# A change to a kernel

A Trainium2 kernel in Tile for eight cores. Each change is traced through the code before it is run; then its result is given, and at the end why.

## The inputs

From the reference program:

~~~python
kernel_name = 'mk_seq_preln_d1_jaxref_r8_a9350a'
~~~

The reference program's inputs, by name, type and shape, before any split over the cores:

~~~text
L0_attn_x: bfloat16 [1, 2048, 128]
L0_attn_Wq: bfloat16 [128, 1024]
L0_attn_bq: bfloat16 [1024]
L0_attn_Wk: bfloat16 [128, 1024]
L0_attn_bk: bfloat16 [1024]
L0_attn_Wv: bfloat16 [128, 1024]
L0_attn_bv: bfloat16 [1024]
L0_attn_Wo: bfloat16 [1024, 128]
L0_attn_bo: bfloat16 [128]
L0_ffn_gate_w: bfloat16 [128, 8]
L0_ffn_w1: bfloat16 [8, 128, 512]
L0_ffn_b1: bfloat16 [8, 512]
L0_ffn_w2: bfloat16 [8, 512, 128]
L0_ffn_b2: bfloat16 [8, 128]
~~~

## The kernel

This version passes the check below.

~~~python
import math
import ml_dtypes
import numpy as np
from concourse import mybir
import concourse.bass as bass
ACT = mybir.ActivationFunctionType
OP = mybir.AluOpType
BF = mybir.dt.bfloat16
F32 = mybir.dt.float32
U32 = mybir.dt.uint32
ENG = mybir.EngineType
GROUPS = [list(range(8))]
ALL = ("core_a", "core_b", "hbm")
def input_shard_spec():
    return {
        "L0_attn_x": (None, ALL, None),
        "L0_ffn_w1": (ALL, None, None),
        "L0_ffn_b1": (ALL, None),
    }
def _tables():
    a = np.arange(2048, dtype=np.float64) * (math.pi / 4096.0)
    cos, tan = np.cos(a), np.tan(a)
    col = np.zeros((8, 128, 6), np.float32)
    row = np.zeros((8, 128, 512), ml_dtypes.bfloat16)
    for r in range(8):
        for t in range(2):
            s = slice(r * 256 + t * 128, r * 256 + t * 128 + 128)
            col[r, :, t] = cos[s]
            col[r, :, 2 + t] = tan[s]
            col[r, :, 4 + t] = 1e-6 / cos[s]
            ratio = 1.0 + tan[s][:, None] * tan[s][None, :]
            row[r, :, 256 + 128 * t:384 + 128 * t] = np.triu(ratio).astype(ml_dtypes.bfloat16)
        row[r, :, 0:256] = tan[r * 256:r * 256 + 256].astype(ml_dtypes.bfloat16)[None, :]
    eye = np.eye(128, dtype=np.float32)
    fold = np.zeros((128, 256), np.float32)
    fold[:, 0:128] = eye - 1.0 / 128.0
    fold[0, 128:256] = 1.0 / 128.0
    return col, row, eye.astype(ml_dtypes.bfloat16), fold.astype(ml_dtypes.bfloat16), eye
def kernel(tc, ins, outs):
    nc = tc.nc
    out = outs[0]
    col_np, row_np, id_np, fold_np, eye_np = _tables()
    col_d = nc.inline_tensor(col_np, name="tab_col")
    row_d = nc.inline_tensor(row_np, name="tab_row")
    id_d = nc.inline_tensor(id_np, name="tab_id")
    fold_d = nc.inline_tensor(fold_np, name="tab_fold")
    eye_d = nc.inline_tensor(eye_np, name="tab_eye")
    order = {ENG.PE, ENG.Activation, ENG.DVE, ENG.Pool, ENG.SP}
    with tc.sbuf_pool(name="sb", bufs=1) as sb, tc.sbuf_pool(name="rot", bufs=4) as rot, \
            tc.psum_pool(name="ps", bufs=1) as psp, tc.manual_schedule(engines=order):
        A0, A1, B0, B1, C0, C1, W0, W1 = range(8)
        gen = [0]
        def bank(b, dtype=F32, shape=None):
            gen[0] += 1
            shape = shape or [128, 1024 if dtype == BF else 512]
            return psp.tile(shape, dtype, name=f"ps{gen[0]}", offset=2048 * b)
        def tl(shape, dtype, name):
            return sb.tile(shape, dtype, name=name)
        def mm(o, lhsT, rhs, start):
            return nc.tensor.matmul(o, lhsT=lhsT, rhs=rhs, start=start, stop=True, skip_group_check=True)
        rc = tl([128, 8, 130], BF, "rc")
        pr_sb = tl([128, 8, 130], BF, "pr_sb")
        w1a = tl([128, 8, 512], BF, "w1a")
        every = [tl([64, 8, 2, 128], BF, f"every{t}") for t in range(2)]
        bkv = tl([128, 512], BF, "bkv")
        nc.gpsimd.memset(bkv[:].bitcast(U32), 0)
        wz = tl([128, 512], BF, "wz")
        nc.vector.memset(wz[:].bitcast(U32), 0)
        mhalf = tl([128, 1], F32, "mhalf")
        nc.vector.memset(mhalf[:], -0.5)
        vcs = [tl([128, 16, 130], BF, f"vcs{t}") for t in range(2)]
        for t in range(2):
            nc.vector.memset(vcs[t][:, :, 64:65], 1.0)
        bp = tl([128, 768], BF, "bp")
        nc.gpsimd.memset(bp[:].bitcast(U32), 0)
        bqp, b1p, b2p = bp[:, 0:128], bp[:, 128:640], bp[:, 640:768]
        pf = tl([128, 8, 130], BF, "pf")
        nc.gpsimd.memset(pf[:, 0, :].bitcast(U32), 0)
        combT = [tl([128, 128], BF, f"combT{t}") for t in range(2)]
        for t in range(2):
            nc.gpsimd.memset(combT[t][:].bitcast(U32), 0)
        def load(eng, shape, dtype, name, src, dst=None):
            t = tl(shape, dtype, name) if dst is None else None
            eng.dma_start(out=t[:] if dst is None else dst, in_=src)
            return t
        x_sb = load(nc.sync, [128, 2, 128], BF, "x_sb", ins["L0_attn_x"][0].rearrange("(t p) d -> p t d", p=128))
        wk = load(nc.scalar, [128, 1024], BF, "wk", ins["L0_attn_Wk"][:, :])
        ident = load(nc.sync, [128, 128], BF, "ident", id_d[:, :])
        load(nc.sync, None, None, None, ins["L0_attn_bk"].ap().rearrange("(a b) -> a b", a=2), bkv[0:2, :])
        wv = load(nc.sync, [128, 1024], BF, "wv", ins["L0_attn_Wv"][:, :])
        pid = nc.scalar.partition_id()
        col = load(nc.scalar, [128, 6], F32, "col", col_d[bass.ds(pid, 1), :, :].squeeze(0))
        bvb = load(nc.sync, [128, 1024], BF, "bvb", ins["L0_attn_bv"][:].unsqueeze(0).broadcast_to((128, 1024)))
        wq = load(nc.sync, [128, 1024], BF, "wq", ins["L0_attn_Wq"][:, :])
        load(nc.sync, None, None, None, ins["L0_attn_bq"].ap().rearrange("(a b) -> a b", a=8), bqp[0:8, :])
        w1o = load(nc.sync, [128, 512], BF, "w1o", ins["L0_ffn_w1"][0])
        load(nc.sync, None, None, None, ins["L0_ffn_b1"][:, :], b1p[0:1, :])
        fold = load(nc.sync, [128, 256], BF, "fold", fold_d[:, :])
        bob = load(nc.sync, [128, 128], BF, "bob", ins["L0_attn_bo"][:].unsqueeze(0).broadcast_to((128, 128)))
        gwb = load(nc.sync, [128, 8], BF, "gwb", ins["L0_ffn_gate_w"][:, :])
        eye = load(nc.sync, [128, 128], F32, "eye", eye_d[:, :])
        load(nc.sync, None, None, None, ins["L0_ffn_b2"][:, :], b2p[0:8, :])
        wo = load(nc.sync, [128, 8, 128], BF, "wo", ins["L0_attn_Wo"].ap().rearrange("(p c) d -> p c d", c=8))
        w2 = tl([128, 8, 4, 128], BF, "w2")
        def load_w2(q):
            s = slice(4 * q, 4 * q + 4)
            nc.sync.dma_start(out=w2[:, s, :, :], in_=ins["L0_ffn_w2"][s].rearrange("e (p c) d -> p e c d", c=4))
        warm = tl([128, 1], F32, "warm")
        nc.scalar.activation(warm[:], mhalf[:], ACT.Gelu)
        row = load(nc.scalar, [128, 512], BF, "row", row_d[bass.ds(pid, 1), :, :].squeeze(0))
        def sel(r, n=128):
            return ident[:, r:r + 1].broadcast_to((128, n))
        dummy = bank(C1)
        for i in range(8):
            mm(dummy[:], wz[:, 0:128], wz[:], True)
        def keep_warm(b, n):
            d = bank(b)
            for i in range(n):
                mm(d[:, 0:256], wz[:, 0:128], wz[:, 0:256], True)
        cc_ctx = tc.collective(replica_groups=GROUPS, sems=5,
                               shared_outs=[rc[:], pr_sb[:], w1a[:], every[0][:], every[1][:]])
        with cc_ctx as cc:
            sem_rc, sem_pr, sem_w1, sem_o0, sem_o1 = cc.sems
            xn = tl([128, 2, 128], BF, "xn")
            xnT = tl([128, 256], BF, "xnT")
            stt = tl([128, 2, 2, 6], F32, "stt")
            mv = tl([128, 2, 2, 2], F32, "mv")
            rs = tl([128, 2, 2], F32, "rs")
            def ln_stats(src, k, t):
                nc.vector.bn_stats(out=stt[:, k, t, :], in_=src)
                nc.vector.bn_aggr(out=mv[:, k, t, :], in_=stt[:, k, t, :])
                nc.vector.tensor_scalar(out=rs[:, k, t:t + 1], in0=mv[:, k, t, 1:2], scalar1=1e-5, scalar2=None, op0=OP.add)
                nc.gpsimd.tensor_tensor(out=rs[:, k, t:t + 1], in0=rs[:, k, t:t + 1], in1=mhalf[:], op=OP.pow)
            def ln_apply(dst, src, k, t):
                nc.vector.tensor_scalar(out=dst, in0=src, scalar1=mv[:, k, t, 0:1], scalar2=rs[:, k, t:t + 1],
                                        op0=OP.subtract, op1=OP.mult)
            for t in range(2):
                ln_stats(x_sb[:, t, :], 0, t)
            kvp = {}
            kvb = {(0, 0, 0): A0, (0, 0, 1): A1, (0, 1, 0): B0, (0, 1, 1): B1,
                   (1, 0, 0): C0, (1, 0, 1): C1, (1, 1, 0): W0, (1, 1, 1): W1}
            def kv_bias(t, kv, h):
                kvp[t, kv, h] = bank(kvb[t, kv, h])
                if kv == 0:
                    mm(kvp[t, kv, h][:], sel(h), bkv[:], True)
            kp = [tl([128, 1024], BF, f"kp{t}") for t in range(2)]
            def vcopy(o, i):
                nc.vector.tensor_copy(out=o, in_=i)
            def kv_mm(t, kv, h):
                ps = kvp[t, kv, h]
                s = slice(512 * h, 512 * h + 512)
                mm(ps[:], xnT[:, 128 * t:128 * t + 128], (wk, wv)[kv][:, s], kv == 1)
                if kv == 0:
                    nc.scalar.activation(kp[t][:, s], ps[:], ACT.Relu, scale=col[:, t:t + 1])
                else:
                    nc.vector.tensor_tensor(out=vcs[t][:, 8 * h:8 * h + 8, 0:64], in0=ps[:].rearrange("p (h d) -> p h d", d=64),
                                            in1=bvb[:, s].rearrange("p (h d) -> p h d", d=64), op=OP.add)
            def v_tan(t, hs=slice(0, 16)):
                nc.vector.tensor_scalar(out=vcs[t][:, hs, 65:130], in0=vcs[t][:, hs, 0:65], scalar1=col[:, 2 + t:3 + t],
                                        scalar2=None, op0=OP.mult)
            def x_tr(t):
                xt = bank((W0, W1)[t], BF)
                nc.tensor.transpose(xt[:, 0:128], xn[:, t, :], ident[:])
                (nc.scalar.copy if t else vcopy)(xnT[:, 128 * t:128 * t + 128], xt[:, 0:128])
            ln_apply(xn[:, 0, :], x_sb[:, 0, :], 0, 0)
            x_tr(0)
            kv_bias(0, 0, 0)
            ln_apply(xn[:, 1, :], x_sb[:, 1, :], 0, 1)
            kv_bias(0, 1, 0)
            kv_mm(0, 1, 0)
            x_tr(1)
            kv_mm(0, 0, 0)
            for t, kv, h in ((0, 1, 1), (0, 0, 1), (1, 1, 0), (1, 0, 0), (1, 1, 1), (1, 0, 1)):
                kv_bias(t, kv, h)
                kv_mm(t, kv, h)
            for h in (0, 8):
                nc.gpsimd.tensor_tensor(out=vcs[0][:, h:h + 8, 65:130], in0=vcs[0][:, h:h + 8, 0:65],
                                        in1=col[:, 2:3].unsqueeze(2).broadcast_to((128, 8, 65)), op=OP.mult)
            v_tan(1, slice(0, 8))
            v_tan(1, slice(8, 16))
            qT = tl([128, 8, 256], BF, "qT")
            qt = tl([128, 8, 256], BF, "qt")
            kT = [tl([128, 8, 128], BF, f"kT{t}") for t in range(2)]
            def q_mm(g, ps):
                for i in range(2):
                    pr = 2 * g + i
                    mm(ps[:, 256 * i:256 * i + 256], bqp, sel(pr, 256), i == 0)
                for i in range(2):
                    pr = 2 * g + i
                    mm(ps[:, 256 * i:256 * i + 256], wq[:, 128 * pr:128 * pr + 128], xnT[:], False)
            def q_act(g, ps):
                s = slice(2 * g, 2 * g + 2)
                nc.scalar.activation(qT[:, s, :], ps[:].rearrange("p (a b) -> p a b", a=2), ACT.Relu)
            def q_tan(eng, g):
                s = slice(2 * g, 2 * g + 2)
                eng.tensor_tensor(out=qt[:, s, :], in0=qT[:, s, :],
                                        in1=row[:, 0:256].unsqueeze(1).broadcast_to((128, 2, 256)), op=OP.mult)
            def k_tr(t, ps):
                for pr in range(8):
                    nc.tensor.transpose(ps[:, 128 * pr:128 * pr + 128], kp[t][:, 128 * pr:128 * pr + 128], ident[:])
            def k_copy(t, ps):
                nc.vector.tensor_copy(out=kT[t][:], in_=ps[:].rearrange("p (a b) -> p a b", a=8))
            st_all = tl([128, 8, 130], BF, "st_all")
            st_0 = tl([128, 8, 130], BF, "st_0")
            def st_mm(t, g, ps, first):
                for i, pr in enumerate(range(2 * g, 2 * g + 2)):
                    for par in range(2):
                        h = 2 * pr + par
                        mm(ps[64 * par:64 * par + 64, i * 130:i * 130 + 130], kp[t][:, 64 * h:64 * h + 64],
                           vcs[t][:, h, :], first and i == 0)
            def st_copy(dst, g, ps, copy):
                copy(dst[:, 2 * g:2 * g + 2, :], ps[:, 0:260].rearrange("p (a f) -> p a f", f=130))
            sbank = [bank(B0), bank(B1), bank(W0), bank(W1)]
            qb = [bank(A0), bank(A1)]
            for t, gs in ((0, (0, 1)), (None, ()), (1, (0, 1)), (0, (2, 3)), (1, (2, 3))):
                for g in gs:
                    st_mm(t, g, sbank[g], t == 0)
                if t == 1:
                    for g in gs:
                        st_copy(st_all, g, sbank[g], nc.scalar.copy if g % 2 else vcopy)
                if t is None:
                    for g in range(2):
                        q_mm(g, qb[g])
                        q_act(g, qb[g])
            inc_rc = cc.remote_dma_broadcast_einops(rc[:], st_all[:], remote_sem=sem_rc, rearrange="R p S f -> S p R f")
            cc.wait_inc(sem_rc, inc_rc, acquire=[rc[:]])
            nc.vector.memset(w2[0:1, 0:4, 0, 0:1], 0.0)
            load_w2(0)
            ktb = bank(C0, BF)
            k_tr(0, ktb)
            k_copy(0, ktb)
            q_tan(nc.gpsimd, 0)
            q_tan(nc.gpsimd, 1)
            qb += [bank(C1), bank(A0)]
            for g in (2, 3):
                q_mm(g, qb[g])
                q_act(g, qb[g])
            q_tan(nc.vector, 2)
            q_tan(nc.gpsimd, 3)
            w1f = tl([128, 512], BF, "w1f")
            o_t = [None, None]
            o_8 = None
            def o_slot(t, pr, par):
                if pr < 7:
                    return o_t[t][:, par, 65 * pr:65 * pr + 65]
                return o_8[:, par, 65 * t:65 * t + 65]
            row_mask = [row[:, 256 + 128 * t:384 + 128 * t] for t in range(2)]
            sms = {}
            def sc_mm(t, quad, ps):
                for i in range(4):
                    pr = 4 * quad + i
                    for par in range(2):
                        r = slice(64 * par, 64 * par + 64)
                        mm(ps[par][:, 128 * i:128 * i + 128], kT[t][r, pr, :], qT[r, pr, 128 * t:128 * t + 128], True)
            raws = {}
            def sc_raw(t, quad, ps, pars=(0, 1)):
                for par in pars:
                    raw = raws[t, quad, par] = rot.tile([128, 4, 128], BF, name="sraw")
                    nc.scalar.copy(raw[:], ps[par][:].rearrange("p (a b) -> p a b", a=4))
            def sc_mul(t, quad, pool=(), pars=(0, 1)):
                for par in pars:
                    sm = sms[t, quad, par] = rot.tile([128, 4, 128], BF, name="smask")
                    (nc.gpsimd if par in pool else nc.vector).tensor_tensor(
                        out=sm[:], in0=raws[t, quad, par][:], in1=row_mask[t].unsqueeze(1).broadcast_to((128, 4, 128)),
                        op=OP.mult)
            def sc_mask(t, quad, ps, pool=(), pars=(0, 1)):
                for par in pars:
                    sc_raw(t, quad, ps, (par,))
                    sc_mul(t, quad, pool, (par,))
            started = set()
            def first(t, pr, par):
                key = (t if pr < 7 else 2, par)
                if key in started:
                    return False
                started.add(key)
                return True
            def intra(t, prs):
                for pr in prs:
                    quad, i = divmod(pr, 4)
                    for par in range(2):
                        mm(o_slot(t, pr, par), sms[t, quad, par][:, i, :], vcs[t][:, 2 * pr + par, 0:65],
                           first(t, pr, par))
            def inter(t, st, prs):
                ts = slice(128 * t, 128 * t + 128)
                for pr in prs:
                    for qq, f in ((qT, 0), (qt, 65)):
                        for par in range(2):
                            r = slice(64 * par, 64 * par + 64)
                            mm(o_slot(t, pr, par), qq[r, pr, ts], st[r, pr, f:f + 65], first(t, pr, par))
            sc0 = [bank(W0), bank(W1)]
            sc_mm(0, 0, sc0)
            sc_raw(0, 0, sc0)
            sc1 = [bank(B0), bank(B1)]
            sc_mm(0, 1, sc1)
            nc.vector.tensor_tensor(out=rc[:, 1:6:2, :], in0=rc[:, 0:5:2, :], in1=rc[:, 1:6:2, :], op=OP.add)
            nc.vector.tensor_tensor(out=pf[:, 3:5, :], in0=rc[:, 1:2, :].broadcast_to((128, 2, 130)), in1=rc[:, 2:4, :], op=OP.add)
            nc.vector.tensor_tensor(out=rc[:, 6, :], in0=rc[:, 5, :], in1=rc[:, 6, :], op=OP.add)
            nc.vector.tensor_copy(out=pf[:, 1:3, :], in_=rc[:, 0:2, :])
            nc.vector.tensor_tensor(out=pf[:, 5:8, :], in0=pf[:, 4:5, :].broadcast_to((128, 3, 130)), in1=rc[:, 4:7, :], op=OP.add)
            nc.vector.memset(w2[0:1, 4:8, 0, 0:1], 0.0)
            load_w2(1)
            inc_pr = cc.remote_dma_broadcast_einops(pr_sb[:], pf[:], remote_sem=sem_pr, rearrange="R p S f -> S p R f")
            cc.wait_inc(sem_pr, inc_pr, acquire=[pr_sb[:]])
            sc_raw(0, 1, sc1)
            sc_mul(0, 0)
            sc_mul(0, 1)
            fb = bank(C1)
            mm(fb[:], fold[:, 0:128], w1o[:], True)
            mm(fb[:], fold[:, 128:256], b1p, False)
            nc.scalar.copy(w1f[:], fb[:])
            inc_w1 = cc.remote_dma_broadcast_einops(w1a[:], w1f[:], remote_sem=sem_w1, repeat="R p f -> S p R f")
            cc.wait_inc(sem_w1, inc_w1, acquire=[w1a[:]])
            ktb = bank(W0, BF)
            k_tr(1, ktb)
            keep_warm(C0, 4)
            o_8 = bank(C0, F32, [128, 2, 512])
            o_t[0] = bank(A0, F32, [128, 2, 512])
            stb = [bank(W1), bank(B0), bank(B1), bank(C1)]
            for g in range(3):
                st_mm(0, g, stb[g], True)
            intra(0, range(4))
            st_mm(0, 3, stb[3], True)
            intra(0, range(4, 8))
            k_copy(1, ktb)
            for g in range(4):
                st_copy(st_0, g, stb[g], vcopy if g % 2 else nc.scalar.copy)
            inter(0, pr_sb, range(8))
            sc0 = [bank(W0), bank(W1)]
            sc_mm(1, 0, sc0)
            o_t[1] = bank(B0, F32, [128, 2, 512])
            xb = tl([128, 2, 128], F32, "xb")
            nc.gpsimd.tensor_tensor(out=xb[:], in0=x_sb[:], in1=bob[:].unsqueeze(1).broadcast_to((128, 2, 128)), op=OP.add)
            gw = tl([128, 8], F32, "gw")
            nc.gpsimd.tensor_copy(out=gw[:], in_=gwb[:])
            o_sb = [tl([128, 8, 2, 64], BF, f"o_sb{t}") for t in range(2)]
            den = [tl([128, 2, 8], F32, f"den{t}") for t in range(2)]
            def o_view(t):
                v = o_t[t][:, :, 0:455].rearrange("p b (a f) -> p b a f", f=65)
                return v, o_8[:, :, 65 * t:65 * t + 65]
            def n_den(t):
                v, v8 = o_view(t)
                e = col[:, 4 + t:5 + t]
                nc.vector.tensor_scalar(out=den[t][:, :, 0:7], in0=v[:, :, :, 64], scalar1=e, scalar2=None, op0=OP.max)
                nc.vector.tensor_scalar(out=den[t][:, :, 7], in0=v8[:, :, 64], scalar1=e, scalar2=None, op0=OP.max)
                nc.vector.reciprocal(den[t][:], den[t][:])
            def n_mul(t, par):
                v, v8 = o_view(t)
                if par < 2:
                    nc.vector.tensor_tensor(out=o_sb[t][:, 0:7, par, :], in0=v[:, par, :, 0:64],
                                            in1=den[t][:, par, 0:7].unsqueeze(2).broadcast_to((128, 7, 64)), op=OP.mult)
                else:
                    nc.vector.tensor_tensor(out=o_sb[t][:, 7, :, :], in0=v8[:, :, 0:64],
                                            in1=den[t][:, :, 7:8].broadcast_to((128, 2, 64)), op=OP.mult)
            def norm(t):
                for par in range(3):
                    n_mul(t, par)
            oT = [tl([128, 8, 128], BF, f"oT{t}") for t in range(2)]
            x2 = tl([128, 2, 128], F32, "x2")
            pb = {}
            def tr_o(t):
                of = o_sb[t][:].rearrange("p a b d -> p (a b d)").rearrange("p (q c) -> p c q", c=8)
                for hf in range(2):
                    pb[t, hf] = bank(((A0, A1), (B0, B1))[t][hf], BF)
                    for c in range(4):
                        nc.tensor.transpose(pb[t, hf][:, 128 * c:128 * c + 128],
                                            of[:, 4 * hf + c, :], ident[:])
            def cp_o(t):
                for hf, copy in enumerate((nc.scalar.copy, vcopy)):
                    copy(oT[t][:, 4 * hf:4 * hf + 4, :], pb[t, hf][:, 0:512].rearrange("p (a b) -> p a b", a=4))
            def wo_mm(t):
                pb[t] = bank((A0, B0)[t])
                for c in range(8):
                    mm(pb[t][:, 0:128], oT[t][:, c, :], wo[:, c, :], c == 0)
            xn2 = tl([128, 2, 128], F32, "xn2")
            xnT2f = tl([128, 256], F32, "xnT2f")
            xnT2 = tl([128, 256], BF, "xnT2")
            top = tl([128, 2, 8], F32, "top")
            df = tl([128, 2, 4], F32, "df")
            comb = tl([128, 2, 8], F32, "comb")
            m12 = tl([128, 2, 2, 8], F32, "m12")
            lgt = tl([128, 2, 8], F32, "lgt")
            lg = {}
            acc0 = tl([128, 2, 128], F32, "acc0")
            def ln2_a(t):
                nc.vector.tensor_tensor(out=x2[:, t, :], in0=pb[t][:, 0:128], in1=xb[:, t, :], op=OP.add)
                ln_stats(x2[:, t, :], 1, t)
            def ln2_b(t):
                ts = slice(128 * t, 128 * t + 128)
                ln_apply(xn2[:, t, :], x2[:, t, :], 1, t)
                tp = bank((A1, B1)[t])
                nc.tensor.transpose(tp[:, 0:128], xn2[:, t, :], eye[:])
                nc.scalar.activation(xnT2[:, ts], tp[:, 0:128], ACT.Copy, bias=1.0)
                nc.scalar.copy(xnT2f[:, ts], tp[:, 0:128])
            def gate_mm(t):
                pb[t] = bank((A0, B0)[t])
                mm(pb[t][:, 0:8], xnT2f[:, 128 * t:128 * t + 128], gw[:], True)
            def gate_a(t):
                lg[t] = lgt[:, t, :]
                nc.scalar.copy(lg[t], pb[t][:, 0:8])
                nc.vector.max(out=top[:, t, :], in_=lg[t])
                nc.vector.tensor_tensor(out=df[:, t, 0:1], in0=top[:, t, 0:1], in1=top[:, t, 1:2], op=OP.subtract)
                nc.scalar.activation(df[:, t, 1:2], df[:, t, 0:1], ACT.Tanh, scale=0.5)
            def gate_b(t):
                nc.vector.tensor_scalar(out=df[:, t, 2:3], in0=df[:, t, 1:2], scalar1=-0.5, scalar2=0.5, op0=OP.mult, op1=OP.add)
                nc.vector.tensor_scalar(out=m12[:, t, 0, :], in0=lg[t], scalar1=top[:, t, 0:1], scalar2=df[:, t, 1:2],
                                        op0=OP.is_equal, op1=OP.mult)
                nc.vector.tensor_scalar(out=m12[:, t, 1, :], in0=lg[t], scalar1=top[:, t, 1:2], scalar2=df[:, t, 2:3],
                                        op0=OP.is_ge, op1=OP.mult)
                nc.vector.tensor_tensor(out=comb[:, t, :], in0=m12[:, t, 0, :], in1=m12[:, t, 1, :], op=OP.add)
            def b2_tr(t):
                pb[t] = bank((A0, B0)[t])
                nc.tensor.transpose(pb[t][0:8, 0:128], comb[:, t, :], eye[:])
                nc.vector.tensor_copy(out=combT[t][0:8, :], in_=pb[t][0:8, 0:128])
            def b2_mm(t):
                pb[t] = bank((A0, B0)[t])
                mm(pb[t][:, 0:128], combT[t][:], b2p, True)
                nc.vector.tensor_tensor(out=acc0[:, t, :], in0=pb[t][:, 0:128], in1=acc[t], op=OP.add)
                acc[t] = acc0[:, t, :]
            hsl = {}
            acc = {0: x2[:, 0, :], 1: x2[:, 1, :]}
            mine = [tl([128, 128], BF, f"mine{t}") for t in range(2)]
            ypl = {}
            def e_h(t, e):
                ps = bank((W0, W1, A1)[(8 * t + e) % 3])
                for c in range(4):
                    mm(ps[:, 128 * c:128 * c + 128], w1a[:, e, c::4], xnT2[:, 128 * t:128 * t + 128], True)
                hs = rot.tile([128, 4, 128], BF, name="hs")
                nc.scalar.activation(hs[:], ps[:].rearrange("p (a b) -> p a b", a=4), ACT.Gelu)
                hsl[t, e] = hs
            def e_y(t, e):
                ps = ypl[t, e] = bank((C0, C1, A0)[(8 * t + e) % 3])
                for c in range(4):
                    mm(ps[:, 0:128], hsl[t, e][:, c, :], w2[:, e, c, :], c == 0)
            def e_acc(t, e):
                nacc = mine[t][:] if e == 7 else rot.tile([128, 128], F32, name="acc")[:]
                nc.vector.scalar_tensor_tensor(out=nacc, in0=ypl[t, e][:, 0:128], scalar=comb[:, t, e:e + 1], in1=acc[t],
                                               op0=OP.mult, op1=OP.add)
                acc[t] = nacc
            n_den(0)
            norm(0)
            sc_mask(1, 0, sc0)
            inter(1, st_0, range(7))
            inter(1, pr_sb, range(7))
            sc1 = [bank(W0), bank(W1)]
            sc_mm(1, 1, sc1)
            tr_o(0)
            cp_o(0)
            intra(1, range(4))
            wo_mm(0)
            keep_warm(A1, 10)
            sc_mask(1, 1, sc1, (), (0,))
            ln2_a(0)
            sc_mask(1, 1, sc1, (), (1,))
            intra(1, range(4, 8))
            inter(1, st_0, [7])
            inter(1, pr_sb, [7])
            ln2_b(0)
            n_den(1)
            n_mul(1, 0)
            n_mul(1, 1)
            n_mul(1, 2)
            e_h(0, 0)
            e_h(0, 1)
            gate_mm(0)
            gate_a(0)
            tr_o(1)
            cp_o(1)
            e_h(0, 2)
            e_y(0, 0)
            gate_b(0)
            wo_mm(1)
            ln2_a(1)
            e_h(0, 3)
            e_y(0, 1)
            e_acc(0, 0)
            e_h(0, 4)
            e_y(0, 2)
            e_acc(0, 1)
            e_h(0, 5)
            e_y(0, 3)
            e_h(0, 6)
            ln2_b(1)
            e_acc(0, 2)
            e_acc(0, 3)
            e_y(0, 4)
            e_h(0, 7)
            e_y(0, 5)
            e_acc(0, 4)
            gate_mm(1)
            gate_a(1)
            e_h(1, 0)
            e_acc(0, 5)
            e_y(0, 6)
            gate_b(1)
            e_acc(0, 6)
            e_h(1, 1)
            e_y(0, 7)
            b2_tr(0)
            b2_mm(0)
            e_acc(0, 7)
            def send(t, sem):
                inc = cc.remote_dma_broadcast_einops(every[t][:], mine[t][:], remote_sem=sem,
                                                     repeat="R (p b) d -> S p R b d", sizes={"b": 2})
                cc.wait_inc(sem, inc, acquire=[every[t][:]])
                nc.sync.dma_start(out=out[0].rearrange("(r t p b) d -> t p r (b d)", r=8, t=2, b=2)[t],
                                  in_=every[t][:].rearrange("p r b d -> p r (b d)"))
            send(0, sem_o0)
            for e in range(8):
                if e < 6:
                    e_h(1, e + 2)
                e_y(1, e)
                e_acc(1, e)
                if e == 1:
                    b2_tr(1)
                    b2_mm(1)
            send(1, sem_o1)
~~~

## The check

Each version is built for the chip and then run in the instruction-level simulator with its race detector on. The run must end, and the outputs must be finite and agree with the reference within bounds. A version can fail by a data race, a semaphore race, a deadlock, NaN or inf, wrong values, a read of memory that it has not written, or a refusal by the build. The simulator fills memory that was never written with NaN and refuses most reads of bytes that still belong to an earlier tile. Tile gives a tile its slot at its first write; tiles of one tag take their slots in the order in which the code first writes them, while other ready work may be reordered; a deadlock over slots is found when the kernel is built. The race detector takes semaphore waits and drains, with what follows from them, as order. Queue order serves between TensorE's matmuls and transposes, except in the row-tile case below; on another engine it does not order a compute instruction's write after an earlier compute instruction's read, whatever the distance. It also counts as data races, when nothing orders them, two engines on one PSUM bank and 32-partition quadrant, reads included; two matmuls from different row tiles of one tiling mode into one bank and quadrant; and two Pool instructions in which different Q7 cores both read or both write the same 16 partitions, the cores being counted from each operand's start partition. A wait on an engine's compute instruction covers its earlier compute instructions. Most reads of SBUF or PSUM bytes last written under another tensor's name are refused, padding included.

## Change 1, to the kernel above

~~~diff
--- before.py
+++ after.py
@@ -219,31 +219,33 @@
                     for g in gs:
                         st_copy(st_all, g, sbank[g], nc.scalar.copy if g % 2 else vcopy)
                 if t is None:
-                    for g in range(2):
-                        q_mm(g, qb[g])
-                        q_act(g, qb[g])
+                    q_mm(0, qb[0])
+                    q_act(0, qb[0])
+                    q_tan(nc.gpsimd, 0)
             inc_rc = cc.remote_dma_broadcast_einops(rc[:], st_all[:], remote_sem=sem_rc, rearrange="R p S f -> S p R f")
             cc.wait_inc(sem_rc, inc_rc, acquire=[rc[:]])
             nc.vector.memset(w2[0:1, 0:4, 0, 0:1], 0.0)
             load_w2(0)
+            q_mm(1, qb[1])
+            q_act(1, qb[1])
+            q_tan(nc.gpsimd, 1)
             ktb = bank(C0, BF)
             k_tr(0, ktb)
             k_copy(0, ktb)
-            q_tan(nc.gpsimd, 0)
-            q_tan(nc.gpsimd, 1)
             qb += [bank(C1), bank(A0)]
             for g in (2, 3):
                 q_mm(g, qb[g])
                 q_act(g, qb[g])
-            q_tan(nc.vector, 2)
-            q_tan(nc.gpsimd, 3)
+                q_tan(nc.gpsimd, g)
             w1f = tl([128, 512], BF, "w1f")
-            o_t = [None, None]
-            o_8 = None
+            o_ab, o_c = [None, None], [None, None]
             def o_slot(t, pr, par):
-                if pr < 7:
-                    return o_t[t][:, par, 65 * pr:65 * pr + 65]
-                return o_8[:, par, 65 * t:65 * t + 65]
+                b, i = ((0, pr) if pr < 6 else (2, pr - 4)) if par == 0 else ((2, pr) if pr < 2 else (1, pr - 2))
+                o = o_c[t][:, 65 * i:65 * i + 65] if b == 2 else o_ab[t][:, b, 65 * i:65 * i + 65]
+                return b, o
+            def o_banks(t):
+                o_ab[t] = bank((A0, B0)[t], F32, [128, 2, 512])
+                o_c[t] = bank((C0, C1)[t])
             row_mask = [row[:, 256 + 128 * t:384 + 128 * t] for t in range(2)]
             sms = {}
             def sc_mm(t, quad, ps):
@@ -268,25 +270,22 @@
                     sc_raw(t, quad, ps, (par,))
                     sc_mul(t, quad, pool, (par,))
             started = set()
-            def first(t, pr, par):
-                key = (t if pr < 7 else 2, par)
-                if key in started:
-                    return False
-                started.add(key)
-                return True
+            def o_mm(t, pr, par, lhsT, rhs):
+                b, o = o_slot(t, pr, par)
+                mm(o, lhsT, rhs, (t, b) not in started)
+                started.add((t, b))
             def intra(t, prs):
                 for pr in prs:
                     quad, i = divmod(pr, 4)
                     for par in range(2):
-                        mm(o_slot(t, pr, par), sms[t, quad, par][:, i, :], vcs[t][:, 2 * pr + par, 0:65],
-                           first(t, pr, par))
+                        o_mm(t, pr, par, sms[t, quad, par][:, i, :], vcs[t][:, 2 * pr + par, 0:65])
             def inter(t, st, prs):
                 ts = slice(128 * t, 128 * t + 128)
                 for pr in prs:
                     for qq, f in ((qT, 0), (qt, 65)):
                         for par in range(2):
                             r = slice(64 * par, 64 * par + 64)
-                            mm(o_slot(t, pr, par), qq[r, pr, ts], st[r, pr, f:f + 65], first(t, pr, par))
+                            o_mm(t, pr, par, qq[r, pr, ts], st[r, pr, f:f + 65])
             sc0 = [bank(W0), bank(W1)]
             sc_mm(0, 0, sc0)
             sc_raw(0, 0, sc0)
@@ -313,64 +312,69 @@
             ktb = bank(W0, BF)
             k_tr(1, ktb)
             keep_warm(C0, 4)
-            o_8 = bank(C0, F32, [128, 2, 512])
-            o_t[0] = bank(A0, F32, [128, 2, 512])
+            o_banks(0)
             stb = [bank(W1), bank(B0), bank(B1), bank(C1)]
             for g in range(3):
                 st_mm(0, g, stb[g], True)
             intra(0, range(4))
             st_mm(0, 3, stb[3], True)
-            intra(0, range(4, 8))
             k_copy(1, ktb)
             for g in range(4):
                 st_copy(st_0, g, stb[g], vcopy if g % 2 else nc.scalar.copy)
-            inter(0, pr_sb, range(8))
+            inter(0, pr_sb, range(6))
+            intra(0, range(4, 8))
+            inter(0, pr_sb, range(6, 8))
             sc0 = [bank(W0), bank(W1)]
             sc_mm(1, 0, sc0)
-            o_t[1] = bank(B0, F32, [128, 2, 512])
-            xb = tl([128, 2, 128], F32, "xb")
-            nc.gpsimd.tensor_tensor(out=xb[:], in0=x_sb[:], in1=bob[:].unsqueeze(1).broadcast_to((128, 2, 128)), op=OP.add)
+            o_banks(1)
             gw = tl([128, 8], F32, "gw")
             nc.gpsimd.tensor_copy(out=gw[:], in_=gwb[:])
-            o_sb = [tl([128, 8, 2, 64], BF, f"o_sb{t}") for t in range(2)]
-            den = [tl([128, 2, 8], F32, f"den{t}") for t in range(2)]
-            def o_view(t):
-                v = o_t[t][:, :, 0:455].rearrange("p b (a f) -> p b a f", f=65)
-                return v, o_8[:, :, 65 * t:65 * t + 65]
-            def n_den(t):
-                v, v8 = o_view(t)
-                e = col[:, 4 + t:5 + t]
-                nc.vector.tensor_scalar(out=den[t][:, :, 0:7], in0=v[:, :, :, 64], scalar1=e, scalar2=None, op0=OP.max)
-                nc.vector.tensor_scalar(out=den[t][:, :, 7], in0=v8[:, :, 64], scalar1=e, scalar2=None, op0=OP.max)
-                nc.vector.reciprocal(den[t][:], den[t][:])
-            def n_mul(t, par):
-                v, v8 = o_view(t)
-                if par < 2:
-                    nc.vector.tensor_tensor(out=o_sb[t][:, 0:7, par, :], in0=v[:, par, :, 0:64],
-                                            in1=den[t][:, par, 0:7].unsqueeze(2).broadcast_to((128, 7, 64)), op=OP.mult)
-                else:
-                    nc.vector.tensor_tensor(out=o_sb[t][:, 7, :, :], in0=v8[:, :, 0:64],
-                                            in1=den[t][:, :, 7:8].broadcast_to((128, 2, 64)), op=OP.mult)
-            def norm(t):
-                for par in range(3):
-                    n_mul(t, par)
+            o_sb = [tl([128, 16, 64], BF, f"o_sb{t}") for t in range(2)]
+            den = [tl([128, 16], F32, f"den{t}") for t in range(2)]
+            c_heads = (1, 3, 12, 14)
+            def n_den(t, parts):
+                for c in parts:
+                    n, d = (4, den[t][:, 12:16]) if c else (12, den[t][:, 0:12].rearrange("p (b a) -> p b a", b=2))
+                    o = (o_c[t][:, 0:260].rearrange("p (a f) -> p a f", f=65)[:, :, 64] if c else
+                         o_ab[t][:, :, 0:390].rearrange("p b (a f) -> p b a f", f=65)[:, :, :, 64])
+                    nc.vector.tensor_scalar(out=d, in0=o, scalar1=col[:, 4 + t:5 + t], scalar2=None, op0=OP.max)
+                    nc.vector.reciprocal(d, d)
+            def n_ab(t, b):
+                v = o_ab[t][:, b, 0:390].rearrange("p (a f) -> p a f", f=65)
+                h = slice(5, 16, 2) if b else slice(0, 12, 2)
+                nc.vector.tensor_tensor(out=o_sb[t][:, h, :], in0=v[:, :, 0:64],
+                                        in1=den[t][:, 6 * b:6 * b + 6].unsqueeze(2).broadcast_to((128, 6, 64)), op=OP.mult)
+            def n_c_act(t):
+                for i, h in enumerate(c_heads):
+                    nc.scalar.activation(o_sb[t][:, h, :], o_c[t][:, 65 * i:65 * i + 64], ACT.Copy, scale=den[t][:, 12 + i:13 + i])
+            def n_c(t):
+                v = o_c[t][:, 0:260].rearrange("p (a f) -> p a f", f=65)
+                for i, h in ((0, 1), (2, 12)):
+                    nc.vector.tensor_tensor(out=o_sb[t][:, h:h + 3:2, :], in0=v[:, i:i + 2, 0:64],
+                                            in1=den[t][:, 12 + i:14 + i].unsqueeze(2).broadcast_to((128, 2, 64)), op=OP.mult)
             oT = [tl([128, 8, 128], BF, f"oT{t}") for t in range(2)]
-            x2 = tl([128, 2, 128], F32, "x2")
+            x2 = tl([128, 128], F32, "x2")
             pb = {}
+            parts = (range(0, 3), range(3, 8))
             def tr_o(t):
-                of = o_sb[t][:].rearrange("p a b d -> p (a b d)").rearrange("p (q c) -> p c q", c=8)
+                of = o_sb[t][:].rearrange("p h d -> p (h d)").rearrange("p (q c) -> p c q", c=8)
                 for hf in range(2):
                     pb[t, hf] = bank(((A0, A1), (B0, B1))[t][hf], BF)
-                    for c in range(4):
-                        nc.tensor.transpose(pb[t, hf][:, 128 * c:128 * c + 128],
-                                            of[:, 4 * hf + c, :], ident[:])
+                    for i, c in enumerate(parts[hf]):
+                        nc.tensor.transpose(pb[t, hf][:, 128 * i:128 * i + 128], of[:, c, :], ident[:])
             def cp_o(t):
                 for hf, copy in enumerate((nc.scalar.copy, vcopy)):
-                    copy(oT[t][:, 4 * hf:4 * hf + 4, :], pb[t, hf][:, 0:512].rearrange("p (a b) -> p a b", a=4))
+                    n = len(parts[hf])
+                    copy(oT[t][:, parts[hf][0]:parts[hf][0] + n, :],
+                         pb[t, hf][:, 0:128 * n].rearrange("p (a b) -> p a b", a=n))
+            yp = {}
+            def resid(t):
+                yp[t] = bank((C0, C1)[t])
+                mm(yp[t][:, 0:128], ident[:], x_sb[:, t, :], True)
+                mm(yp[t][:, 0:128], ident[:], bob[:], False)
             def wo_mm(t):
-                pb[t] = bank((A0, B0)[t])
                 for c in range(8):
-                    mm(pb[t][:, 0:128], oT[t][:, c, :], wo[:, c, :], c == 0)
+                    mm(yp[t][:, 0:128], oT[t][:, c, :], wo[:, c, :], False)
             xn2 = tl([128, 2, 128], F32, "xn2")
             xnT2f = tl([128, 256], F32, "xnT2f")
             xnT2 = tl([128, 256], BF, "xnT2")
@@ -378,25 +382,27 @@
             df = tl([128, 2, 4], F32, "df")
             comb = tl([128, 2, 8], F32, "comb")
             m12 = tl([128, 2, 2, 8], F32, "m12")
-            lgt = tl([128, 2, 8], F32, "lgt")
+            lgt = tl([128, 8], F32, "lgt")
             lg = {}
-            acc0 = tl([128, 2, 128], F32, "acc0")
+            acc0 = tl([128, 128], F32, "acc0")
             def ln2_a(t):
-                nc.vector.tensor_tensor(out=x2[:, t, :], in0=pb[t][:, 0:128], in1=xb[:, t, :], op=OP.add)
-                ln_stats(x2[:, t, :], 1, t)
+                ln_stats(yp[t][:, 0:128], 1, t)
             def ln2_b(t):
                 ts = slice(128 * t, 128 * t + 128)
-                ln_apply(xn2[:, t, :], x2[:, t, :], 1, t)
+                ln_apply(xn2[:, t, :], yp[t][:, 0:128], 1, t)
                 tp = bank((A1, B1)[t])
                 nc.tensor.transpose(tp[:, 0:128], xn2[:, t, :], eye[:])
+                if t == 0:
+                    nc.scalar.copy(x2[:], yp[t][:, 0:128])
                 nc.scalar.activation(xnT2[:, ts], tp[:, 0:128], ACT.Copy, bias=1.0)
                 nc.scalar.copy(xnT2f[:, ts], tp[:, 0:128])
             def gate_mm(t):
-                pb[t] = bank((A0, B0)[t])
-                mm(pb[t][:, 0:8], xnT2f[:, 128 * t:128 * t + 128], gw[:], True)
+                lg[t] = bank((A0, B1)[t])[:, 0:8]
+                mm(lg[t], xnT2f[:, 128 * t:128 * t + 128], gw[:], True)
             def gate_a(t):
-                lg[t] = lgt[:, t, :]
-                nc.scalar.copy(lg[t], pb[t][:, 0:8])
+                if t:
+                    nc.scalar.copy(lgt[:], lg[t])
+                    lg[t] = lgt[:]
                 nc.vector.max(out=top[:, t, :], in_=lg[t])
                 nc.vector.tensor_tensor(out=df[:, t, 0:1], in0=top[:, t, 0:1], in1=top[:, t, 1:2], op=OP.subtract)
                 nc.scalar.activation(df[:, t, 1:2], df[:, t, 0:1], ACT.Tanh, scale=0.5)
@@ -408,16 +414,22 @@
                                         op0=OP.is_ge, op1=OP.mult)
                 nc.vector.tensor_tensor(out=comb[:, t, :], in0=m12[:, t, 0, :], in1=m12[:, t, 1, :], op=OP.add)
             def b2_tr(t):
-                pb[t] = bank((A0, B0)[t])
-                nc.tensor.transpose(pb[t][0:8, 0:128], comb[:, t, :], eye[:])
-                nc.vector.tensor_copy(out=combT[t][0:8, :], in_=pb[t][0:8, 0:128])
+                ps = bank(B1)
+                nc.tensor.transpose(ps[0:8, 0:128], comb[:, t, :], eye[:])
+                nc.vector.tensor_copy(out=combT[t][0:8, :], in_=ps[0:8, 0:128])
             def b2_mm(t):
-                pb[t] = bank((A0, B0)[t])
-                mm(pb[t][:, 0:128], combT[t][:], b2p, True)
-                nc.vector.tensor_tensor(out=acc0[:, t, :], in0=pb[t][:, 0:128], in1=acc[t], op=OP.add)
-                acc[t] = acc0[:, t, :]
+                if t:
+                    mm(yp[1][:, 0:128], combT[1][:], b2p, False)
+                    nc.scalar.copy(acc0[:], yp[1][:, 0:128])
+                    acc[1] = acc0[:]
+                else:
+                    ps = bank(B1)
+                    mm(ps[:, 0:128], combT[0][:], b2p, True)
+                    nacc = rot.tile([128, 128], F32, name="acc")[:]
+                    nc.vector.tensor_tensor(out=nacc, in0=ps[:, 0:128], in1=acc[0], op=OP.add)
+                    acc[0] = nacc
             hsl = {}
-            acc = {0: x2[:, 0, :], 1: x2[:, 1, :]}
+            acc = {0: x2[:]}
             mine = [tl([128, 128], BF, f"mine{t}") for t in range(2)]
             ypl = {}
             def e_h(t, e):
@@ -428,7 +440,7 @@
                 nc.scalar.activation(hs[:], ps[:].rearrange("p (a b) -> p a b", a=4), ACT.Gelu)
                 hsl[t, e] = hs
             def e_y(t, e):
-                ps = ypl[t, e] = bank((C0, C1, A0)[(8 * t + e) % 3])
+                ps = ypl[t, e] = bank((C0, A0, B0)[(8 * t + e) % 3])
                 for c in range(4):
                     mm(ps[:, 0:128], hsl[t, e][:, c, :], w2[:, e, c, :], c == 0)
             def e_acc(t, e):
@@ -436,68 +448,74 @@
                 nc.vector.scalar_tensor_tensor(out=nacc, in0=ypl[t, e][:, 0:128], scalar=comb[:, t, e:e + 1], in1=acc[t],
                                                op0=OP.mult, op1=OP.add)
                 acc[t] = nacc
-            n_den(0)
-            norm(0)
-            sc_mask(1, 0, sc0)
-            inter(1, st_0, range(7))
-            inter(1, pr_sb, range(7))
+            n_den(0, (1, 0))
+            n_c_act(0)
+            n_ab(0, 0)
+            n_ab(0, 1)
+            sc_mask(1, 0, sc0, (0,))
+            inter(1, st_0, range(6))
+            inter(1, pr_sb, range(6))
+            tr_o(0)
+            cp_o(0)
+            resid(0)
             sc1 = [bank(W0), bank(W1)]
             sc_mm(1, 1, sc1)
-            tr_o(0)
-            cp_o(0)
+            sc_raw(1, 1, sc1)
             intra(1, range(4))
             wo_mm(0)
+            inter(1, st_0, range(6, 8))
+            inter(1, pr_sb, range(6, 8))
             keep_warm(A1, 10)
-            sc_mask(1, 1, sc1, (), (0,))
             ln2_a(0)
-            sc_mask(1, 1, sc1, (), (1,))
+            sc_mul(1, 1, (), (0,))
+            ln2_b(0)
+            sc_mul(1, 1, (), (1,))
             intra(1, range(4, 8))
-            inter(1, st_0, [7])
-            inter(1, pr_sb, [7])
-            ln2_b(0)
-            n_den(1)
-            n_mul(1, 0)
-            n_mul(1, 1)
-            n_mul(1, 2)
+            n_den(1, (0, 1))
+            n_ab(1, 0)
+            n_ab(1, 1)
+            n_c(1)
             e_h(0, 0)
             e_h(0, 1)
             gate_mm(0)
             gate_a(0)
+            e_h(0, 2)
+            e_y(0, 0)
             tr_o(1)
             cp_o(1)
-            e_h(0, 2)
-            e_y(0, 0)
             gate_b(0)
-            wo_mm(1)
-            ln2_a(1)
             e_h(0, 3)
             e_y(0, 1)
+            resid(1)
+            wo_mm(1)
             e_acc(0, 0)
+            ln2_a(1)
+            e_acc(0, 1)
             e_h(0, 4)
             e_y(0, 2)
-            e_acc(0, 1)
             e_h(0, 5)
             e_y(0, 3)
+            e_acc(0, 2)
             e_h(0, 6)
+            e_y(0, 4)
             ln2_b(1)
-            e_acc(0, 2)
             e_acc(0, 3)
-            e_y(0, 4)
             e_h(0, 7)
             e_y(0, 5)
             e_acc(0, 4)
             gate_mm(1)
             gate_a(1)
             e_h(1, 0)
+            e_y(0, 6)
             e_acc(0, 5)
-            e_y(0, 6)
             gate_b(1)
-            e_acc(0, 6)
+            b2_tr(0)
             e_h(1, 1)
             e_y(0, 7)
-            b2_tr(0)
             b2_mm(0)
+            e_acc(0, 6)
             e_acc(0, 7)
+            b2_tr(1)
             def send(t, sem):
                 inc = cc.remote_dma_broadcast_einops(every[t][:], mine[t][:], remote_sem=sem,
                                                      repeat="R (p b) d -> S p R b d", sizes={"b": 2})
@@ -509,8 +527,7 @@
                 if e < 6:
                     e_h(1, e + 2)
                 e_y(1, e)
+                if e == 0:
+                    b2_mm(1)
                 e_acc(1, e)
-                if e == 1:
-                    b2_tr(1)
-                    b2_mm(1)
             send(1, sem_o1)
~~~

### Trace

**Step 1, inventory in diff order.**
- Query hunk: only g=0 stays in the state loop. g=1 moves behind `load_w2(0)`, and all four `q_tan` go to Pool. Banks A0, A1, C1, A0.
- `o_slot`/`o_banks`: 16 heads in three banks per t. `o_ab` is A0+A1 or B0+B1; `o_c` is C0 or C1.
- `o_mm`: start flag keyed by (t, bank).
- t=0 attention: `intra(0, 4..8)` moves between two `inter` pieces.
- `o_sb` [128,16,64], `den` [128,16]; new `n_den`, `n_ab`, `n_c_act`, `n_c`.
- `tr_o`/`cp_o` split 3+5. `resid` puts x and bo into `yp` (C0/C1), and `wo_mm` adds to it. `xb` goes.
- LN2 reads `yp`; `x2`, `lgt`, `acc0` shrink. The gate uses A0/B1 and the b2 helpers B1. `b2_mm(1)` accumulates in `yp[1]`.
- `e_y` banks become C0, A0, B0. The closing schedule is reordered.

**Step 2, query move.** `qb = [bank(A0), bank(A1)]`. A1's last reader is the relu of k/v tile (0,0,1), earlier in code. `q_mm(1, qb[1])` precedes `q_act(1, qb[1])`, and `q_mm(3)` reuses A0 after `q_act(0)`. `q_tan` reads `qT` and `row`, both SBUF, so Pool may take it. Every operand starts at partition 0, so no Q7 core crosses another's partitions. All of `qt` is written before `inter`.

**Step 3, head map.** par 0: pr 0..5 give bank 0, i=0..5; pr 6, 7 give bank 2, i=2, 3. par 1: pr 0, 1 give bank 2, i=0, 1; pr 2..7 give bank 1, i=0..5. Ends are 390 and 260 fp32, under 512. Heads in `o_c` are 1, 3, 12, 14, equal to `c_heads`. `slice(0, 12, 2)` is 0..10 and `slice(5, 16, 2)` is 5..15, six each. `n_c` takes 1, 3 and 12, 14. All 16 rows of `o_sb` are written before `tr_o`, and `den` indices 6b+a and 12+i agree.

**Step 4, start flags.** t=0: pr0 par0 opens bank 0, pr0 par1 opens bank 2, pr2 par1 opens bank 1, each the first write there. Later columns find clear bits and overwrite, then accumulate. t=1 opens them in `inter(1, st_0, range(6))` in the same order. Output partitions are all 128, so one start clears all four quadrants. No group loses bits.

**Step 5, row tiles.** Does `o_c` now mix row tiles in one bank? `inter` contracts over rows 0:64 for par 0 and 64:128 for par 1. Previously each bank saw one parity; now C0 gets rows 64:128 from pr 0, 1 and rows 0:64 from pr 6, 7. The Trainium skill's PSUM page says different row tiles may not access one bank at once and leaves the synchronisation to software. t=0 order: `inter(0, pr_sb, range(6))`, `intra(0, range(4, 8))`, `inter(0, pr_sb, range(6, 8))`. The middle call contracts over all 128 rows and writes C0 itself at pr 6, 7. It is not another tile of the 64-row mode, so queue order puts it after the first group and before the last.

**Step 6, same for t=1.** C1 gets rows 64:128 in the `range(6)` calls. Then come full-row `resid(0)`, `intra(1, range(4))` (which writes C1 at pr 0, 1) and `wo_mm(0)`, and only then rows 0:64 from `inter(1, st_0, range(6, 8))`. Banks 0 and 1 each still see one parity. The mixing is separated in both halves, provided order through a full-row matmul is counted as transitive.

**Step 7, output bank reuse.** `o_banks(0)` takes A0/A1 after all query reads and C0 after `keep_warm`, which nobody reads. `stb` holds B0, B1, C1 and is read by `st_copy` before `inter(1, ...)` first writes `o_ab[1]` and `o_c[1]`. `resid(0)` takes C0 after `n_den` and `n_c_act`; `resid(1)` takes C1 after `n_c(1)`.

**Step 8, two engines on one bank.** `n_c_act` reads C0 on ScalarE. `n_den` read C0 on VectorE, but the activation needs its `den` result, which orders them; VectorE's `n_ab` is on A0/A1. In `ln2_b(0)`, `ln_apply` and `nc.scalar.copy(x2[:], ...)` both read `yp[0]`. They share one tile and bank, a pair the framework serialises, reads included. `cp_o` uses two banks.

**Step 9, legality.** The activation takes a [128,1] fp32 `scale` on Copy with its input in PSUM; ScalarE accepts pointer scales, and the immediate bias is default. `bn_stats`, `max` and `tensor_scalar` each have one PSUM tensor. The transposes fill 640 bf16 columns, 1280 B of one bank. Pool's `sc_mul` touches SBUF only.

**Step 10, residual sum.** `resid` opens with x (start True) and adds bo. `wo_mm` has no start, and no other start hits C0 before it. `yp[0]` is read for x2 before `e_y(0, 0)` takes C0. C1 is out of the `e_y` list, so `yp[1]` lives until `b2_mm(1)`, which adds the b2 term on set bits; `acc0` then holds x2+b2. `acc[1]` is set at e=0 before `e_acc(1, 0)`. LN2(1) read `yp[1]` before that add, so its statistics exclude b2.

**Step 11, expert banks.** `e_y(0,0..7)`: C0, A0, B0, C0, A0, B0, C0, A0; (1,0) is B0. `e_y(0,3)` follows `e_acc(0,0)`, `e_y(0,4)` follows `e_acc(0,1)`, `e_y(0,5)` follows `e_acc(0,2)`, `e_y(0,6)` follows `e_acc(0,3)`, `e_y(0,7)` follows `e_acc(0,4)`, and (1,0) follows `e_acc(0,5)`. `lg[0]` in A0 is last read in `gate_b(0)`, before `e_y(0,1)`. B0's `cp_o(1)` read precedes `e_y(0,2)`.

**Step 12, B1.** Occupants in turn: `pb[1,1]`, `tp`, `lg[1]`, the b2 transpose, the b2 product, the second transpose. Each reader is written before the next occupant; `lg[1]` is copied to `lgt` in `gate_a(1)`.

**Step 13, rotating tags.** `hs` runs at most three ahead of its reader in four slots. `sraw` 7 and 8 replace tiles read by `sc_mul(0, 1)`. `smask` 5..8 replace tiles whose `intra(0, ...)` is already issued. The extra `acc` tile extends a chain where each is read by the next. Every slot wait points backwards in code, so no cycle forms.

**Step 14, weighing.** No fault was found. The riskiest new access is the shared `o_c` bank written from both row tiles, closed by `intra(0, range(4, 8))` and `intra(1, range(4))` standing between. Next comes Copy with a pointer scale. The forecast is a pass.

Verdict before the run: it passes the check (chance of passing: 85 in 100).

### Result

The version failed with a data race.

~~~text
concourse.bass_interp.WorkerRaceCondition: Worker process crashed during simulation: 1 (exit code 1), 2 (exit code 1), 3 (exit code 1), 4 (exit code 1), 5 (exit code 1), 6 (exit code 1), 7 (exit code 1), 8 (exit code 1)
Worker 1 raised bass_rust.PsumBankConflict: PSUM bank conflict (core 0): PE WRITE(ps29_387) and the earlier PE WRITE(ps29_387) both use PSUM bank 4, partitions 0-31, and nothing orders them: the earlier instruction is PE instruction #280 and engine PE is only synchronized with PE instructions through #216. PSUM collision: two Tensor Engine matmuls from different row tiles (stationary operands at SBUF partitions 64 and 0, tiling mode 64x128) write the same PSUM bank quadrant (partitions 0-127 and 0-127) without ordering. The PE array runs different row tiles of one tiling mode concurrently; on  [cut]
Prior Instruction I-428 :  PE Matmult out=[dt.float32@ps29_387_set+65:[[512, 128], [1, 65]]] in=[dt.bfloat16@pr_sb_106_set+66755:[[1040, 64], [1, 65]], dt.bfloat16@qt_233_set+131328:[[2048, 64], [1, 128]]] start_tensor_calc=False stop_tensor_calc=True tile_size=(64, 128) tile_position=(64, 0) ldweights=False  layer=timed_kernel
Current Instruction I-453 :  PE Matmult out=[dt.float32@ps29_387_set+130:[[512, 128], [1, 65]]] in=[dt.bfloat16@pr_sb_106_set+780:[[1040, 64], [1, 65]], dt.bfloat16@qT_232_set+1536:[[2048, 64], [1, 128]]] start_tensor_calc=False stop_tensor_calc=True tile_size=(64, 128) tile_position=(0, 0) ldweights=False  layer=timed_kernel
Prior Instruction Traceback:
File "kernel.py", line 324, in kernel
inter(0, pr_sb, range(6))
File "kernel.py", line 288, in inter
o_mm(t, pr, par, qq[r, pr, ts], st[r, pr, f:f + 65])
File "kernel.py", line 275, in o_mm
mm(o, lhsT, rhs, (t, b) not in started)
~~~

## Trying a fix

I-428 is `inter(0, pr_sb, range(6))` at pr 1, par 1, `qt`: rows 64:128 into `ps29_387`, columns 65 up. I-453, 25 later, is the first matmul of `range(6, 8)`: pr 6, par 0, rows 0:64, columns 130 up. The new `o_slot` puts both parities into `o_c[0]`, bank 4. The eight full-row matmuls of `intra(0, range(4, 8))` between them are only queue order; PE is synchronised through #216, the earlier matmul is #280. The message is cut after that. A repair that keeps these two row tiles in one bank needs a semaphore wait or an explicit drain. One-parity banks would need four per t, so a small VectorE read of `o_c[0]` fits: it waits for PE, and the next PE write there waits for it. For t=1, `tr_o(0)`, `cp_o(0)` and `wo_mm(0)` already supply such waits.

~~~diff
--- before.py
+++ after.py
@@ -323,4 +323,6 @@
                 st_copy(st_0, g, stb[g], vcopy if g % 2 else nc.scalar.copy)
             inter(0, pr_sb, range(6))
+            o_gap = tl([128, 2], F32, "o_gap")
+            nc.vector.tensor_copy(out=o_gap[:], in_=o_c[0][:, 64:66])
             intra(0, range(4, 8))
             inter(0, pr_sb, range(6, 8))
~~~

Columns 64 and 65 belong to pr 0 and pr 1, both written, so the read meets no NaN and follows the last row-64 matmul. `intra` at pr 6 then writes the same bank and must wait for VectorE, which also orders the later `inter`. The columns differ, so this rests on bank-level tracking. The tile adds 8 bytes of data per partition, and no wait points forward. A fault hidden later in the reordered tail is the main remaining risk. Chance of passing: 85 in 100.

The patched version passed the check.

The pass confirms that one VectorE read of `o_c[0]` supplies the missing wait, and that `tr_o(0)`, `cp_o(0)` and `wo_mm(0)` left nothing to report for t=1. It shows nothing of a chip, where the patched version was not run. The try's count of four one-parity banks per t holds only if t=0 and t=1 share none: before the change, with the `o_8` pair shared, six banks held one parity each for both t. The patch cures the fault and keeps all of the change. It gives up an overlap: from pr 6, par 0 of `intra(0, range(4, 8))`, TensorE waits for the read.

## Why change 1 failed

The rule is the check's own: between TensorE's matmuls and transposes queue order serves, except for two matmuls from different row tiles of one tiling mode into one bank and quadrant. Before the change `o_t[t][:, par, ...]` and `o_8[:, par, ...]` gave each bank one parity, with the `o_8` pair shared by both t, so no wait was needed.

The Trainium skill's PSUM page says that overlapping writes from different row tiles of one tiling mode into one bank and quadrant raise a collision. Overlap across the 24 matmuls in between was not run, so harm on a chip is unclear.

The trace in hindsight. Step 5 found the right bank and the right pair, then closed it with "so queue order puts it after the first group and before the last". An intervening full-row matmul was assumed to carry order transitively, with no line behind it. The needed question was which wait TensorE makes between the two `inter` calls on something that follows the first. `intra(0, range(4, 8))` waits for masked scores whose matmuls were issued earlier, and `inter(0, pr_sb, range(6, 8))` adds no newer wait.

Step 6 gave the same invalid reason for C1. There a real chain exists: `tr_o(0)` follows the `range(6)` calls, `cp_o(0)` waits for it, and `wo_mm(0)` waits for `cp_o(0)` before the `range(6, 8)` calls. The patched version passed with that part untouched. Step 14 repeated the unsupported closure and dropped the proviso of step 6.

To carry over. When a repacking puts outputs of matmuls from different row tiles of one tiling mode into one PSUM bank and quadrant, look for a semaphore chain or a drain that covers the earlier write before the later one. Matmuls standing between them in the queue are not accepted as that order by this check.
